# A change to a kernel

A Trainium2 kernel in raw Bass. Each change is traced through the code before it is run; then its result is given, and at the end why.

## The inputs

From the reference program:

~~~python
kernel_name = 'mk_gnn_ffn_d1_gnn_r8_d2da37'
~~~

The reference program's inputs, by name, type and shape:

~~~text
x: float32 [6250, 256]
src: int32 [200000]
dst: int32 [200000]
L0_gnn_W1: float32 [256, 256]
L0_gnn_b1: float32 [256]
L0_gnn_W2: float32 [256, 256]
L0_gnn_b2: float32 [256]
L0_gnn_W3: float32 [256, 256]
L0_gnn_b3: float32 [256]
L0_ffn_attention_mask: float32 [8, 1, 1, 512]
L0_ffn_wr: float32 [256, 1]
L0_ffn_br: float32 [1]
L0_ffn_w1: float32 [256, 1024]
L0_ffn_b1: float32 [1024]
L0_ffn_w2: float32 [1024, 256]
L0_ffn_b2: float32 [256]
~~~

## The kernel

This version passes the check below. Parts that the changes do not touch are left out, as marked.

~~~python
from contextlib import ExitStack
import math
import numpy as np
import concourse.bass as bass
from concourse import mybir
ALU = mybir.AluOpType
ACT = mybir.ActivationFunctionType
AX = mybir.AxisListType
F32 = mybir.dt.float32
F16 = mybir.dt.float16
I32 = mybir.dt.int32
RED = bass.bass_isa.ReduceOp
P = 128
D = 256
HALVES = D // P
N = 6250
TILES = -(-N // P)
NP = TILES * P
LAST = N - (TILES - 1) * P
E = 200000
EJ = 13
ET = P * EJ
ETILES = -(-E // P)
W = 8
WC = W * TILES
WINDOWS = NP // W
WCOLS = -(-WINDOWS // P)
WTAIL = WINDOWS - (WCOLS - 1) * P
BLK = 448
BLOCKS = NP // BLK
PAIRS = BLOCKS // 2
PAIR_TILES = 2 * BLK // P
MIDDLE = PAIR_TILES // 2
PAIR_W = 2 * W
BW = BLK // PAIR_W
BWIN = BLK // W
HW = P // W // 2
# ... lines 38 to 44 stand in the diff
MARGIN = 3.9
HID = 4 * D
HM = HID // P
KEEP = max(1, int(0.5 * N)) - 1
ASCALE = 0.25
EPS = 1e-5
BN = 6
EARLY = 4
LAG = 2
PIECES = (0, 1, 3, 7, 14, 21, 28, 35, 42)
def quota(w):
    reach = [math.sqrt(min(d, N) / N) for d in (w * W, w * W + W)]
    n = E * (reach[1] - reach[0])
    return max(1, math.ceil((n + MARGIN * math.sqrt(n)) / P))
QUOTA = [quota(w) for w in range(WINDOWS)]
CH = -(-sum(QUOTA) // P)
QUOTA[-1] += CH * P - sum(QUOTA)
STEPS = CH * P
FIRST = [sum(QUOTA[:w]) for w in range(WINDOWS + 1)]
WINDOW_OF = [w for w in range(WINDOWS) for _ in range(QUOTA[w])]
RUNS = [(w, next((v for v in range(w, WINDOWS) if QUOTA[v] != QUOTA[w]), WINDOWS))
        for w in range(WINDOWS) if w == 0 or QUOTA[w] != QUOTA[w - 1]]
def build(nc, x, dst_rows, edges, gw, gb, wr, br, w1, b1, w2, b2, out):
    ctx = ExitStack()
    with ctx:
        def sb(name, shape, dt):
            return ctx.enter_context(nc.sbuf_tensor(name, shape, dt))
        def sem(name):
            return ctx.enter_context(nc.semaphore(name))
        adj = nc.dram_tensor("adj", (BLOCKS, P, TILES * BLK), F16, kind="Internal").ap()
        dinv_dram = nc.dram_tensor("dinv_dram", (TILES, P), F32, kind="Internal").ap()
        turned_xn = nc.dram_tensor("turned_xn", (PAIRS, P, 2 * BLK * HALVES), F32, kind="Internal").ap()
        big_a = sb("big_a", [P, TILES * D], F32)
# ... lines 78 to 84 stand in the diff
        dinv_col = root_col[:, PAIR_TILES:PAIR_TILES + TILES]
        ident = sb("ident", [P, P], F32)
        ones = sb("ones", [P, P], F32)
        ones16 = sb("ones16", [P, P], F16)
        peaks = sb("peaks", [P, TILES], F32)
        route = sb("route", [P, TILES], F32)
        gw_sb = sb("gw_sb", [P, 3, HALVES, D], F32)
        gb_sb = sb("gb_sb", [P, 3, HALVES], F32)
        b2_b, b1_sb, br_b = sb("b2_b", [P, D], F32), sb("b1_sb", [P, HM], F32), sb("br_b", [P, 1], F32)
        wr_b = sb("wr_b", [P, D], F32)
        small = sb("small", [P, 16], F32)
        smalli = sb("smalli", [P, 8], I32)
        hh = big_a[:].bitcast(F16).rearrange("p (q n) -> p q n", q=2)
        blocks16 = [big_a[:].bitcast(F16)[:, 0:TILES * BLK].rearrange("p (s d) -> p s d", s=TILES),
                    big_b[:].rearrange("p (s d) -> p s d", s=TILES)]
        chunk = big_b[:].rearrange("p (c k d) -> p c k d", c=CHUNKS, k=KC)
        build_adjacency(nc, sem, dst_rows, edges, x, adj, big_a, big_b, row_space, root_col, feat_all, ident, ones, ones16,
                        gw, gb, wr, br, b1, b2, gw_sb, gb_sb, b1_sb, wr_b, br_b, b2_b, small, blocks16)
        for l in range(3):
            layer(nc, sem, l, adj, feat, hh, chunk, row_space, dinv_row, dinv_col, gw_sb, gb_sb, small, smalli, peaks, ident,
                  dinv_dram, x, wr_b, route, turned_xn)
        finish(nc, sem, feat, big_a, big_b, ones, small, smalli, route, turned_xn, br_b, w1, b1_sb, w2, b2_b, out)
def build_adjacency(nc, sem, dst_rows, edges, x, adj, big_a, big_b, row_space, root_col, feat_all, ident, ones, ones16,
                    gw, gb, wr, br, b1, b2, gw_sb, gb_sb, b1_sb, wr_b, br_b, b2_b, small, blocks16):
    with ExitStack() as ctx:
        def sb(name, shape, dt):
            return ctx.enter_context(nc.sbuf_tensor(name, shape, dt))
        def ps(name, shape, dt):
            return ctx.enter_context(nc.psum_tensor(name, shape, dt))
        def carve(area, at, n):
            at[0] += n
            return area[:, at[0] - n:at[0]]
        at_a, at_b, at_r = [0], [0], [0]
        rows = carve(big_a, at_a, ET)
        larger = carve(big_a, at_a, EJ * WINDOWS // 2).bitcast(F16).rearrange("p (j w) -> p j w", j=EJ)
        window_i = carve(big_a, at_a, STEPS).bitcast(I32)
        iota_i = carve(big_a, at_a, WC).bitcast(I32)
        thr_i = carve(big_a, at_a, WINDOWS).bitcast(I32)
        later = big_b[:].bitcast(F32)
        offset_i = carve(later, at_b, STEPS).bitcast(I32)
        offset_f = carve(later, at_b, STEPS)
        spans = [(c, k) for c in range(CH) for k in range(WINDOW_OF[c * P] // P, WINDOW_OF[c * P + P - 1] // P + 1)]
        pick = carve(later, at_b, len(spans) * P).rearrange("p (i s) -> p i s", s=P)
        thr16 = carve(later, at_b, WINDOWS // 2).bitcast(F16)
        lo_row = carve(later, at_b, WINDOWS + 1)
        quota_row = carve(later, at_b, WINDOWS)
        window_f = carve(big_a, at_a, STEPS)
        gathered = feat_all[:, LAG + TILES - CH:LAG + TILES, :]
        found_rows = carve(later, at_b, WCOLS * P).rearrange("p (k e) -> p k e", k=WCOLS)
        running = sb("running", [P, P], F32)
        first_j, per_tile = sb("first_j", [P, EJ], F32), sb("per_tile", [P, EJ], F32)
        before = sb("before", [1, P], F32)
        carry = sb("carry", [P, 1], F32)
        col_i, col_f, thr_col = sb("col_i", [P, WCOLS], I32), sb("col_f", [P, WCOLS], F32), sb("thr_col", [P, WCOLS], F32)
        tile_i, inside, low = sb("tile_i", [P, WCOLS], I32), sb("inside", [P, WCOLS], F32), sb("low", [P, WCOLS], F32)
        step_i, step_w = sb("step_i", [P, CH], I32), sb("step_w", [P, CH], F32)
        part_i = sb("part_i", [P, 1], I32)
        part_f = sb("part_f", [P, 1], F32)
        order = sb("order", [P, 1], F32)
        rounds_f, rounds_i = sb("rounds_f", [1, 4], F32), sb("rounds_i", [1, 2], I32)
        rest = sb("rest", [P, WINDOWS], F32)
        hi_i = sb("hi_i", [P, 2, P], I32)
        key_f, slo_f = sb("key_f", [P, 2, P], F32), sb("slo_f", [P, 2, P], F32)
        more = sb("more", [P, 8], F32)
# ... lines 149 to 158 stand in the diff
        root_pair = sb("root_pair", [P, 2 * BLK], F32)
        moments = sb("moments", [P, 4], F32)
        junk = sb("junk", [P, D], F32)
        total, minus_mean, spread_of, rstd = (moments[:, i:i + 1] for i in range(4))
# ... lines 163 to 169 stand in the diff
        c_init, c_pool, c_dve, weights_in, first_in, rows_in = (sem(n) for n in (
            "c_init", "c_pool", "c_dve", "weights_in", "first_weights_in", "rows_in"))
        p_carry, p_tiles, p_steps, p_order, p_sum, low_out = (sem(n) for n in (
            "p_carry", "p_tiles", "p_steps", "p_order", "p_colsum", "low_out"))
        row_in = [sem(f"row_in{k}") for k in range(WCOLS)]
        pair_in = [sem(f"pair_in{c}") for c in range(CH)]
        chunk_f, chunk_t = sem("chunk_unpacked"), sem("chunk_turned")
        hot, used, evac, deg, degout, free, over, passed = (sem(n) for n in (
            "hot", "used", "evac", "deg", "degout", "free", "over", "passed"))
        stored, x_early, x_late, x_tail, cols, cols_out = (sem(n) for n in (
            "stored", "x_early", "x_late", "x_tail", "cols", "cols_out"))
        moment, l_root, l_cent, l_rec, l_n, l_t, l_o, l_mm, l_h = (sem(n) for n in (
            "moment", "l_root", "l_centred", "l_reciprocal", "l_normed", "l_turned", "l_stationary", "l_product", "l_h"))
        more_step, more_in, more_ready, more_sum, more_out = (sem(n) for n in (
            "more_step", "more_in", "more_hot", "more_sum", "more_out"))
        pw = [ps(f"pw{i}", [P, 2, 512], F32) for i in range(2)]
        pd, pc, px, ph = (ps(n, [P, 512], F32) for n in ("degrees", "roots_by_node", "turned_x", "product"))
        chunk_ps = pc[:, 256:512].rearrange("p (r s) -> p r s", r=2)
        by_rows = pw[0][:, 0, :]
        counted = pw[0][:, 1, 0:WCOLS]
        offsets = pw[0][:, 1, 64:64 + CH]
        own_window = pw[0][:, 1, 128:128 + CH]
        colsum = px
        disorder = pc[:, 200:201]
# ... lines 194 to 200 stand in the diff
                def done(ins, name=None):
                    steps["all"] += 1
                    if name:
                        steps[name] = steps["all"]
                    ins.then_inc(c_dve, 1)
                    dve.wait_ge(c_dve, steps["all"])
                done(dve.memset(ones[:], 1.0))
                done(dve.memset(zeros16[:], 0.0))
                done(dve.memset(ones16[:], 1.0), "ones")
                dve.wait_ge(c_pool, 2)
                done(dve.tensor_copy(thr16, thr_i))
                done(dve.tensor_copy(col_f[:], col_i[:]))
                done(dve.tensor_scalar(thr_col[:], col_f[:], float(W), None, ALU.mult))
                dve.wait_ge(rows_in, 16)
                done(dve.tensor_reduce(per_tile[:], rows.rearrange("p (j e) -> p j e", j=EJ), AX.X, ALU.max))
                done(dve.tensor_tensor_scan(first_j[:], per_tile[:], per_tile[:], -1.0, ALU.max, ALU.max), "row ends")
                dve.wait_ge(c_init, 2)
                done(dve.tensor_copy(diagonal[:], ident[:, 0:W]))
                done(dve.memset(before[:, 0:1], -1.0))
                dve.wait_ge(p_carry, 1)
                done(dve.tensor_tensor_scan(before[:, 1:P], by_rows[0:1, 0:P - 1], ident[0:1, 1:P], -1.0, ALU.max,
                                            ALU.max), "before")
                dve.wait_ge(p_carry, 2)
                done(dve.tensor_copy(carry[:], by_rows[:, 128:129]))
                done(dve.tensor_scalar(per_tile[:], first_j[:], carry[:], None, ALU.max))
                for j in range(EJ):
                    done(dve.tensor_scalar(larger[:, j, :], thr16, per_tile[:, j:j + 1], None, ALU.is_gt),
                         f"larger {j}")
                dve.wait_ge(c_pool, TABLES)
                done(dve.tensor_copy(window_f[0:1], window_i[0:1]))
                done(dve.tensor_copy(offset_f[0:1], offset_i[0:1]), "rows of steps")
                dve.wait_ge(p_tiles, 1)
                done(dve.tensor_copy(tile_i[:], counted), "tile of each window")
                falls = larger[:].rearrange("p j w -> p (j w)").bitcast(F32)[:, 0:ET - 1]
                done(dve.tensor_tensor(falls, rows[:, 0:ET - 1], rows[:, 1:ET], ALU.is_gt))
                done(dve.tensor_reduce(order[:], falls, AX.X, ALU.max))
                done(dve.tensor_tensor(carry[:], carry[:], rows[:, 0:1], ALU.is_gt))
                done(dve.tensor_tensor(order[:], order[:], carry[:], ALU.max), "order")
                dve.wait_ge(first_in, 16)
                done(dve.scalar_tensor_tensor(absw[:], gw_sb[:, 0], -1.0, gw_sb[:, 0], ALU.mult, ALU.max), "magnitudes")
                for i, (c, k) in enumerate(spans):
# ... lines 242 to 248 stand in the diff
                    dve.wait_ge(row_in[k], 16)
                    done(dve.tensor_tensor_scan(running[0:n], found_rows[0:n, k], found_rows[0:n, k], -1.0, ALU.max, ALU.max))
                    done(dve.tensor_scalar(running[0:n], running[0:n], thr_col[0:n, k:k + 1], 0.0, ALU.is_lt, ALU.add,
                                           accum_out=inside[0:n, k:k + 1]))
                done(dve.scalar_tensor_tensor(low[:], counted, float(P), inside[:], ALU.mult, ALU.add), "low")
                dve.wait_ge(p_steps, 1)
                done(dve.tensor_scalar(step_i[:], offsets, float(E), None, ALU.min), "edge of each step")
                done(dve.tensor_scalar(step_w[:], own_window, float(W), None, ALU.mult))
                def unpack(c):
                    par = c % 2
                    pairs = gathered[:, c, :].bitcast(I32).rearrange("p (e i) -> p i e", i=2)
                    dve.wait_ge(pair_in[c], 16)
                    if c >= 2:
                        dve.wait_ge(chunk_t, c - 1)
                    done(dve.tensor_scalar(hi_i[:, par], pairs[:, 1], 7, None, ALU.arith_shift_right))
                    done(dve.tensor_scalar(key_f[:, par], pairs[:, 0], step_w[:, c:c + 1], float(TILES), ALU.subtract,
                                           ALU.mult))
                    done(dve.tensor_tensor(key_f[:, par], key_f[:, par], hi_i[:, par], ALU.add))
                    done(dve.scalar_tensor_tensor(slo_f[:, par], hi_i[:, par], float(-P), pairs[:, 1], ALU.mult, ALU.add),
                         f"unpacked {c}")
                def settle(c):
                    s = slice(c * P, c * P + P)
                    dve.wait_ge(chunk_t, c + 1)
                    done(dve.tensor_copy(key[:, s], chunk_ps[:, 0]))
                    done(dve.tensor_copy(slo[:, s], chunk_ps[:, 1]), f"settled {c}")
# ... lines 274 to 286 stand in the diff
                    done(dve.tensor_scalar(small[:, 1:2], small[:, 1:2], 1.01 * D ** 0.5, None, ALU.mult), "bound")
                    dve.wait_ge(low_out, 32)
                    dve.wait_ge(c_pool, TABLES + 6 + len(RUNS))
                    done(dve.memset(lo_row[:, WINDOWS:WINDOWS + 1], float(E)))
                    done(dve.tensor_copy(part_f[:], part_i[:]))
                    done(dve.tensor_tensor(rest[:], lo_row[:, 1:WINDOWS + 1], lo_row[:, 0:WINDOWS], ALU.subtract))
                    done(dve.tensor_tensor(rest[:], rest[:], quota_row, ALU.subtract))
                    done(dve.tensor_reduce(rounds_f[:, 0:1], rest[0:1], AX.X, ALU.max))
                    done(dve.tensor_scalar(rounds_f[:, 0:1], rounds_f[:, 0:1], 0.0, float(P - 1), ALU.max, ALU.add))
                    done(dve.tensor_copy(rounds_i[:, 0:1], rounds_f[:, 0:1]))
                    done(dve.tensor_scalar(rounds_i[:, 0:1], rounds_i[:, 0:1], 7, None, ALU.arith_shift_right))
                    done(dve.tensor_copy(rounds_f[:, 0:1], rounds_i[:, 0:1]))
                    dve.wait_ge(p_order, 1)
                    done(dve.tensor_scalar(rounds_f[:, 1:2], disorder[0:1], 0.0, float(ETILES), ALU.is_gt, ALU.mult))
                    done(dve.tensor_tensor(rounds_f[:, 0:1], rounds_f[:, 0:1], rounds_f[:, 1:2], ALU.max))
                    done(dve.tensor_scalar(rounds_f[:, 1:2], rounds_f[:, 0:1], 1.0, float(BWIN - 1), ALU.min, ALU.mult))
                    done(dve.tensor_scalar(rounds_f[:, 1:2], rounds_f[:, 1:2], 1.0, None, ALU.add))
                    done(dve.tensor_scalar(rounds_f[:, 0:1], rounds_f[:, 0:1], 1.0, None, ALU.max))
                    done(dve.tensor_copy(rounds_i[:], rounds_f[:, 0:2]))
                    done(dve.tensor_tensor(rest[:], lo_row[:, 0:WINDOWS], quota_row, ALU.add))
                    done(dve.tensor_scalar(rest[:], rest[:], part_f[:], None, ALU.add), "rounds")
                unpack(0)
                unpack(1)
                settle(0)
                j = 0
                for g in range(TILES):
                    for u in range(HW * 2):
                        w = g * HW * 2 + u
# ... lines 315 to 322 stand in the diff
                        if w == HW:
                            count_rounds()
                    dve.wait_ge(l_root, g + 1)
                    dve.reciprocal(rstd, rstd).then_inc(l_rec, 1)
                dve.wait_ge(weights_in, 144)
            @block.tensor
            def _(pe):
                def turn_chunk(c):
                    pe.wait_ge(c_dve, steps[f"unpacked {c}"])
                    if c:
                        pe.wait_ge(c_dve, steps[f"settled {c - 1}"])
                    pe.transpose(chunk_ps[:, 0], key_f[:, c % 2], ident[:])
                    pe.transpose(chunk_ps[:, 1], slo_f[:, c % 2], ident[:]).then_inc(chunk_t, 1)
                def window(w):
                    v, h = w // 2, w % 2
                    bank = pw[v % 2][:, h, 0:WC]
                    group, u = w // (2 * HW), w % (2 * HW)
                    if h == 0 and v >= 2:
                        pe.wait_ge(evac, v - 1)
                    pe.matmul(bank.rearrange("p (d s) -> p s d", s=TILES)[:, group, :],
# ... lines 343 to 352 stand in the diff
                def overflow(b, again, inner, n):
                    if b:
                        pe.wait_ge(degout, b)
                    if b > 1:
                        pe.wait_ge(cols_out, b // 2)
                    with pe.Fori(0, again):
                        with pe.Fori(0, inner):
                            pe.reg_add(n, n, 1)
                            pe.wait_ge(more_ready, pe.snap(n))
                            pe.sem_inc(passed, 1)
                            pe.matmul(pd[:, 0:WC], more_hot[:, WC:WC + P], more_hot[:, 0:WC], start=True,
                                      stop=True, skip_group_check=True).then_inc(more_sum, 1)
                def by_node():
                    for i in range(PAIR_TILES):
                        mm = pe.matmul(pd[:, i:i + 1], root_pair[:, i * P:(i + 1) * P], ident[:, 0:1], start=True,
                                       stop=True, skip_group_check=True)
                    mm.then_inc(cols, 1)
                def turn(g):
                    pe.wait_ge(l_n, g + 1)
                    for f in range(HALVES):
                        mm = pe.transpose(px[:, f * P:(f + 1) * P], normed[:, f * P:(f + 1) * P], ident[:])
                    mm.then_inc(l_t, 1)
                def product(g):
                    pe.wait_ge(l_o, g + 1)
                    pe.wait_ge(l_h, g + 1)
                    for f in range(HALVES):
                        mm = pe.matmul(ph[:, 0:D], turned[:, f * P:(f + 1) * P], gw_sb[:, 0, f, :], start=f == 0,
                                       stop=f == HALVES - 1)
                    mm.then_inc(l_mm, 1)
                def degrees(b, k0):
                    if k0 == 0:
                        pe.wait_ge(evac, b * BW + BW)
                        pe.wait_ge(over, b + 1)
                        if b:
                            pe.wait_ge(degout, b)
                    for k in range(k0 * KC, k0 * KC + KC):
                        mm = pe.matmul(pd[:, 0:BLK], ones16[:], blocks16[b % 2][:, k, :], start=k == 0, stop=k == TILES - 1,
                                       skip_group_check=True)
                    mm.then_inc(deg, 1)
                pe.wait_ge(c_init, 2)
                pe.wait_ge(c_dve, steps["row ends"])
                pe.matmul(by_rows[0:1, 0:P], first_j[:, EJ - 1:EJ], ident[:], start=True, stop=True).then_inc(p_carry, 1)
                pe.wait_ge(c_dve, steps["before"])
                pe.matmul(by_rows[:, P:P + 1], before[:], ones[0:1, 0:1], start=True, stop=True).then_inc(p_carry, 1)
                pe.matmul(counted, zeros16[:, 0:P], zeros16[:, 0:WCOLS], start=True, stop=False, skip_group_check=True)
                for j in range(EJ):
                    pe.wait_ge(c_dve, steps[f"larger {j}"])
                    for k in range(WCOLS):
                        n = P if k < WCOLS - 1 else WTAIL
                        mm = pe.matmul(counted[0:n, k:k + 1], larger[:, j, k * P:k * P + n], ones16[:, 0:1], start=False,
                                       stop=j == EJ - 1, skip_group_check=True)
                mm.then_inc(p_tiles, 1)
                pe.wait_ge(c_dve, steps["order"])
                pe.matmul(disorder, ones[:], order[:], start=True, stop=True, skip_group_check=True).then_inc(p_order, 1)
                pe.wait_ge(c_dve, steps["magnitudes"])
                for f in range(HALVES):
                    mm = pe.matmul(colsum[:, 0:D], ones[:], absw[:, f], start=f == 0, stop=f == HALVES - 1)
                mm.then_inc(p_sum, 1)
                pe.wait_ge(c_dve, steps["low"])
                for c in range(CH):
                    s = slice(c * P, c * P + P)
                    pe.matmul(own_window[:, c:c + 1], window_f[0:1, s], ones[0:1, 0:1], start=True, stop=True,
                              skip_group_check=True)
                    pe.matmul(offsets[:, c:c + 1], offset_f[0:1, s], ones[0:1, 0:1], start=True, stop=False,
                              skip_group_check=True)
                    mine = [(i, k) for i, (e, k) in enumerate(spans) if e == c]
                    for i, k in mine:
                        mm = pe.matmul(offsets[:, c:c + 1], pick[:, i], low[:, k:k + 1], start=False, stop=i == mine[-1][0],
                                       skip_group_check=True)
                mm.then_inc(p_steps, 1)
                turn_chunk(0)
                turn_chunk(1)
                again, inner, n = (pe.alloc_register(r) for r in ("rounds_left", "windows_left", "windows_summed"))
                pe.reg_mov(n, 0)
                pe.matmul(ph[:, 0:D], zeros16[:, 0:P], zeros16[:], start=True, stop=True).then_inc(l_mm, 1)
                pe.wait_ge(c_pool, TABLES + 5)
                for half in range(2 * TILES):
                    g, b, at = half // 2, half // BHALVES, half % BHALVES
                    for w in range(half * HW, half * HW + HW):
                        window(w)
# ... lines 433 to 443 left out
                    if half == 0:
                        pe.wait_ge(c_dve, steps["bound"])
# ... lines 446 to 454 left out
            def _(act):
# ... lines 456 to 483 left out
                def out_windows(half, between):
                    g = half // 2
                    for u in range(HG):
# ... lines 487 to 490 left out
                        act.wait_ge(used, FIRST[2 * v + 2])
                        act.activation(blocks16[b % 2][:, :, at * PAIR_W:at * PAIR_W + PAIR_W]
                                       .rearrange("p s (h d) -> p s h d", h=2),
                                       pw[v % 2][:, :, 0:WC].rearrange("p h (d s) -> p s h d", s=TILES), ACT.Copy,
# ... lines 495 to 504 left out
                def overflow():
                    with act.Fori(0, again):
                        with act.Fori(0, inner):
# ... lines 508 to 510 left out
                            act.activation(more_sums[:], pd[:, 0:WC].rearrange("p (d s) -> p s d", s=TILES), ACT.Copy,
# ... lines 512 to 533 left out
            def _(pool):
# ... lines 535 to 540 left out
                pool.iota(iota_i, pattern=[[1, WC]], base=0, channel_multiplier=0).then_inc(c_pool, 1)
                for a, b in RUNS:
                    q = QUOTA[a]
                    s = slice(FIRST[a], FIRST[b])
# ... lines 545 to 558 left out
                pool.wait_ge(c_dve, steps["tile of each window"])
# ... lines 560 to 573 left out
                def each(ins):
                    ins.then_inc(more_step, 1)
# ... lines 576 to 579 left out
                for b in range(BLOCKS):
                    blk = blocks16[b % 2]
                    each(pool.memset(start_of, 0.0))
                    with pool.Fori(0, again):
                        each(pool.memset(base_of, float(b * BWIN * WC)))
                        with pool.Fori(0, inner) as u:
# ... lines 586 to 594 left out
                            each(pool.tensor_scalar(high_part, node, 1.0 / P, -0.5 + 0.5 / P, ALU.mult, ALU.add))
                            each(pool.tensor_scalar(high_part, high_part, 1.5 * 2.0 ** 23, None, ALU.add))
                            each(pool.tensor_scalar(high_part, high_part, -1.5 * 2.0 ** 23, None, ALU.add))
                            each(pool.tensor_scalar(low_part, high_part, -float(P), node, ALU.mult, ALU.add))
                            each(pool.tensor_scalar(node, edge, float(TILES), base_of, ALU.mult, ALU.subtract))
                            each(pool.tensor_tensor(node, node, high_part, ALU.add))
                            each(pool.tensor_scalar(more_hot[:, 0:WC], iota16[:], node, None, ALU.is_equal))
                            each(pool.tensor_scalar(more_hot[:, WC:WC + P], iota16[:, 0:P], low_part, None, ALU.is_equal))
# ... lines 603 to 608 left out
                            each(pool.tensor_scalar(base_of, base_of, float(WC), None, ALU.add))
# ... lines 610 to 612 left out
            def _(sp):
# ... lines 614 to 622 left out
                with nc.allow_non_contiguous_dma(reason="small vectors"):
                    sp.dma_start(b1_sb[:], b1.rearrange("(m p) -> p m", p=P)).then_inc(s, 16)
                    sp.dma_start(wr_b[:], wr.rearrange("d o -> o d").broadcast_to([P, D])).then_inc(s, 16)
                sp.dma_start(br_b[:], br.rearrange("(o d) -> o d", o=1).broadcast_to([P, 1])).then_inc(s, 16)
                sp.dma_start(b2_b[:], b2.rearrange("(o d) -> o d", o=1).broadcast_to([P, D])).then_inc(s, 16)
# ... lines 628 to 660 left out
                sp.dma_start(lo_row[:, 0:WINDOWS], lo_dram.rearrange("(o k) p -> o (k p)", o=1)[:, 0:WINDOWS]
                             .broadcast_to([P, WINDOWS])).then_inc(low_out, 16)
# ... lines 663 to 666 left out
def layer(nc, sem, l, adj, feat, hh, chunk, row_space, dinv_row, dinv_col, gw_sb, gb_sb, small, smalli, peaks, ident,
          dinv_dram, x, wr_b, route, turned_xn):
    last = l == 2
    with ExitStack() as ctx:
        def sb(name, shape):
            return ctx.enter_context(nc.sbuf_tensor(f"{name}{l}", shape, F32))
# ... lines 673 to 682 left out
        pmax, amax, scale, unscale = (small[:, i:i + 1] for i in range(4))
# ... lines 684 to 689 left out
        if last:
            xp = [ps(f"turn{i}_") for i in range(2)]
            junk = row_space[:, NP + 2 * BLK * HALVES:NP + 2 * BLK * HALVES + D]
# ... lines 693 to 695 left out
            xt = row_space[:, NP:NP + HALVES * PAIR_TILES * P].rearrange("p (f n) -> p f n", f=HALVES)
            x_in, x_pad, own, root, n_t, n_o, n_st, x_free = (sem(n) for n in (
                "x_in", "x_pad", "own", "root", "xn_turned", "xn_out", "xn_stored", "xt_free"))
        OWN = 4 * PAIR_TILES + 3
        with nc.Block() as block:
            @block.sync
            def _(sp):
# ... lines 703 to 719 left out
                if l == 0:
# ... lines 721 to 723 left out
                    sp.dma_start(dinv_row, dinv_dram.rearrange("(o t) p -> o (t p)", o=1).broadcast_to([P, NP])).then_inc(d_row, 16)
# ... lines 725 to 744 left out
            def _(pe):
# ... lines 746 to 777 left out
                def turn_xn(p):
                    pe.wait_ge(own, p * OWN + 3 * PAIR_TILES + 2 + 1)
# ... lines 780 to 807 left out
            def _(dve):
# ... lines 809 to 816 left out
                else:
                    dve.tensor_reduce(pmax, peaks[:], AX.X, ALU.max).then_inc(m_v, 1)
# ... lines 819 to 823 left out
                dve.tensor_scalar(scale.bitcast(I32), expo, -1.0, float((127 + 127 + 13) << 23), ALU.mult,
                                  ALU.add).then_inc(m_v, 1)
                dve.tensor_scalar(unscale, expo.bitcast(F32), 2.0 ** -13 / ASCALE, None, ALU.mult).then_inc(m_v, 1)
                dve.wait_ge(m_v, 5)
                if l == 0:
                    dve.tensor_scalar(factor[:], dinv_col, scale, None, ALU.mult).then_inc(m_v, 1)
                    dve.wait_ge(m_v, 6)
                    with dve.Fori(0, PAIRS) as q:
                        for i in range(PAIR_TILES):
                            t = dve.snap(q * PAIR_TILES + i)
                            dve.wait_ge(m_hi, t + 1)
                            dve.scalar_tensor_tensor(hh[:, 1, bass.ds(t * D, D)], h32[:, bass.ds(t * D, D)],
                                                     factor[:, bass.ds(t, 1)], hh[:, 0, bass.ds(t * D, D)], ALU.mult,
                                                     ALU.subtract).then_inc(m_lo, 1)
                    dve.wait_ge(d_row, 32)
                else:
                    for i, t0 in enumerate(PIECES):
                        dve.wait_ge(m_hi, i + 1)
                        s = slice(t0 * D, (PIECES + (TILES,))[i + 1] * D)
                        dve.scalar_tensor_tensor(hh[:, 1, s], h32[:, s], scale, hh[:, 0, s], ALU.mult,
                                                 ALU.subtract).then_inc(m_lo, 1)
                if last:
                    dve.sem_inc(own, 1)
                    dve.wait_ge(m_lo, len(PIECES))
                    dve.memset(feat[:, TILES - 1, :], 0.0).then_inc(x_pad, 1)
                def scaled(b, par):
                    dve.wait_ge(a_used, b * CHUNKS + CHUNKS)
                    for f in range(HALVES):
                        dve.wait_ge(a_out, b * HALVES + f + 1)
                        dve.tensor_tensor(tmp[:, f], ap[par][f][:, 0:BLK], dinv_row[:, bass.ds(b * BLK, BLK)],
                                          ALU.mult).then_inc(a_scaled, 1)
                def next_h(p):
                    for i in range(PAIR_TILES):
                        t = p * PAIR_TILES + i if isinstance(p, int) else dve.snap(p * PAIR_TILES + i)
                        dve.wait_ge(g_mm, t + 2)
                        dve.tensor_reduce(peaks[:, bass.ds(t, 1)], hp[i % 2][:, 0:D], AX.X, ALU.max,
                                          apply_absolute_value=True).then_inc(g_peak, 1)
                        dve.tensor_scalar(feat[:, bass.ds(t, 1), :].rearrange("p o d -> p (o d)"), hp[i % 2][:, 0:D],
                                          dinv_col[:, bass.ds(t, 1)], None, ALU.mult).then_inc(g_h, 1)
                def next_x(p):
# ... lines 864 to 871 left out
                    for i in range(PAIR_TILES):
                        t = p * PAIR_TILES + i if isinstance(p, int) else dve.snap(p * PAIR_TILES + i)
                        dve.bn_stats(stats[:, i, :], feat[:, bass.ds(t, 1), :].rearrange("p o d -> p (o d)")).then_inc(own, 1)
                    dve.wait_ge(own, p * OWN + PAIR_TILES + base)
                    dve.sem_inc(a_passed, 1)
                    for i in range(PAIR_TILES):
                        dve.bn_aggr(aggr[:, i, :], stats[:, i, :]).then_inc(own, 1)
                    dve.wait_ge(own, p * OWN + 2 * PAIR_TILES + base)
                    dve.tensor_scalar(rstd[:], aggr[:, :, 1], EPS, None, ALU.add).then_inc(own, 1)
                    dve.wait_ge(root, p + 1)
                    dve.reciprocal(rstd[:], rstd[:]).then_inc(own, 1)
                    dve.wait_ge(own, p * OWN + 2 * PAIR_TILES + 2 + base)
                    dve.wait_ge(n_t, p * PAIR_TILES + 1)
                    for i in range(PAIR_TILES):
                        t = p * PAIR_TILES + i if isinstance(p, int) else dve.snap(p * PAIR_TILES + i)
                        dve.tensor_scalar(xn[:, i], feat[:, bass.ds(t, 1), :].rearrange("p o d -> p (o d)"),
                                          aggr[:, i, 0:1], rstd[:, i:i + 1], ALU.subtract, ALU.mult).then_inc(own, 1)
                    for i in range(PAIR_TILES):
                        t = p * PAIR_TILES + i if isinstance(p, int) else dve.snap(p * PAIR_TILES + i)
                        dve.wait_ge(own, p * OWN + 3 * PAIR_TILES + 2 + i + base)
                        dve.scalar_tensor_tensor(junk, xn[:, i], 1.0, wr_b[:], ALU.mult, ALU.mult,
                                                 accum_out=route[:, bass.ds(t, 1)]).then_inc(own, 1)
                    seven = feat[:, bass.ds(p * PAIR_TILES, PAIR_TILES), :]
                    dve.tensor_tensor(seven, seven, xn[:], ALU.add).then_inc(own, 1)
                    dve.wait_ge(own, p * OWN + OWN + base)
# ... lines 897 to 908 left out
            def _(act):
# ... lines 910 to 923 left out
                else:
                    for i, t0 in enumerate(PIECES):
                        s = slice(t0 * D, (PIECES + (TILES,))[i + 1] * D)
# ... lines 927 to 934 left out
                def root_of(p):
                    act.wait_ge(own, p * OWN + 2 * PAIR_TILES + 1 + 1)
# ... lines 937 to 968 left out
def finish(nc, sem, nodes, big_a, big_b, ones, small, smalli, route, turned_xn, br_b, w1, b1_sb, w2, b2_b, out):
    with ExitStack() as ctx:
        def sb(name, shape, dt=F32):
            return ctx.enter_context(nc.sbuf_tensor(name, shape, dt))
# ... lines 973 to 982 left out
        part, greater, room = (small[:, i:i + 1] for i in (8, 9, 10))
        bound, tried, flip = (smalli[:, i:i + 1] for i in (1, 2, 3))
# ... lines 985 to 992 left out
        with nc.Block() as block:
# ... lines 994 to 1020 left out
            def _(dve):
                def done(ins, name=None):
                    steps["all"] += 1
                    if name:
                        steps[name] = steps["all"]
                    ins.then_inc(s_v, 1)
                    dve.wait_ge(s_v, steps["all"])
# ... lines 1028 to 1030 left out
                done(dve.tensor_scalar(zeros[:], real[:], -1.0, 3.4e38, ALU.add, ALU.mult))
                done(dve.tensor_tensor(score[:], route[:], real[:], ALU.mult))
                done(dve.tensor_tensor(score[:], score[:], zeros[:], ALU.add))
                done(dve.memset(zeros[:], 0.0))
                for r in range(32):
                    if r == 0:
                        ins = dve.tensor_scalar(flags[:], score[:], 0.0, 0.0, ALU.is_ge, ALU.add, accum_out=part)
                    else:
                        done(dve.tensor_scalar(tried, bound, 1 << (31 - r), None, ALU.bitwise_xor))
                        ins = dve.tensor_scalar(flags[:], score[:], tried.bitcast(F32), 0.0, ALU.is_ge, ALU.add,
                                                accum_out=part)
                    ins.then_inc(s_part, 1)
                    dve.wait_ge(s_count, r + 1)
                    if r == 0:
                        done(dve.tensor_scalar(bound, count[:, 0:1], float(KEEP), -1.0, ALU.is_ge, ALU.add))
                    else:
                        done(dve.tensor_scalar(flip, count[:, 0:1], float(KEEP), float(1 << (31 - r)), ALU.is_ge, ALU.mult))
                        done(dve.tensor_tensor(bound, bound, flip, ALU.bitwise_xor))
                edge = bound.bitcast(F32)
                done(dve.tensor_scalar(tie[:], score[:], edge, None, ALU.is_equal), "ties")
# ... lines 1051 to 1053 left out
                done(dve.tensor_scalar(room, counts[:, 128:129], -1.0, float(KEEP), ALU.mult, ALU.add))
# ... lines 1055 to 1058 left out
                done(dve.scalar_tensor_tensor(tie[:], ahead[:], room, tie[:], ALU.is_lt, ALU.mult))
                done(dve.tensor_tensor(chosen[:], chosen[:], tie[:], ALU.add))
                done(dve.tensor_tensor(gate[:], chosen[:], route[:], ALU.mult))
                with dve.Fori(0, PAIRS) as c:
                    for i in range(PAIR_TILES):
# ... lines 1064 to 1068 left out
                        dve.scalar_tensor_tensor(tile, summed[:, i % 2], gate[:, bass.ds(t, 1)], tile, ALU.mult,
# ... lines 1070 to 1150 left out
~~~

## The check

Each version is built for the chip and then run in the instruction-level simulator with its race detector on. The run must end, and the outputs must be finite and agree with the reference within bounds. A version can fail by a data race, a semaphore race, a deadlock, NaN or inf, wrong values, a read of memory that it has not written, or a refusal by the build. The simulator fills memory that was never written with NaN and refuses most reads of bytes that still belong to an earlier tile.

## Change 1, to the kernel above

~~~diff
--- before.py
+++ after.py
@@ -38,7 +38,8 @@
 HG = HW // 2
 HALF = HG * PAIR_W
 BHALVES = BLK // HALF
-RING = 6
+RING = 3
+TOGETHER = 4
 KC = 7
 CHUNKS = TILES // KC
 PAD = 8191
@@ -78,7 +79,7 @@
         big_b = sb("big_b", [P, TILES * BLK], F16)
         feat_all = sb("feat", [P, LAG + TILES, D], F32)
         feat = feat_all[:, LAG:LAG + TILES, :]
-        row_space = sb("row_space", [P, max(STEPS + STEPS // 2 + RING * (WC + P) + (PAIR_TILES + 2) * D,
+        row_space = sb("row_space", [P, max(STEPS + RING * TOGETHER * (WC + P) // 2 + (PAIR_TILES + 2) * D,
                                             NP + 2 * BLK * HALVES + D)], F32)
         dinv_row = row_space[:, 0:NP]
         root_col = sb("root_col", [P, PAIR_TILES + TILES], F32)
@@ -149,10 +150,12 @@
         more_i = sb("more_i", [P, 4], I32)
         more_hot = sb("more_hot", [P, WC + P], F16)
         more_sums = sb("more_sums", [P, TILES, W], F16)
-        key = carve(row_space, at_r, STEPS)
+        key = carve(row_space, at_r, STEPS // 2).bitcast(F16)
         slo = carve(row_space, at_r, STEPS // 2).bitcast(F16)
-        ohi = carve(row_space, at_r, RING * WC).bitcast(F16).rearrange("p (r i n) -> p r i n", r=RING, i=2)
-        olo = carve(row_space, at_r, RING * P).bitcast(F16).rearrange("p (r n i) -> p r n i", r=RING, i=2)
+        ohi = carve(row_space, at_r, RING * TOGETHER * WC // 2).bitcast(F16).rearrange("p (r n i) -> p r n i", r=RING,
+                                                                                       i=TOGETHER)
+        olo = carve(row_space, at_r, RING * TOGETHER * P // 2).bitcast(F16).rearrange("p (r n i) -> p r n i", r=RING,
+                                                                                      i=TOGETHER)
         xs = carve(row_space, at_r, PAIR_TILES * D).rearrange("p (t d) -> p t d", t=PAIR_TILES)
         normed = carve(row_space, at_r, D)
         turned = carve(row_space, at_r, D)
@@ -163,7 +166,7 @@
         eps_sb = sb("eps", [P, 1], F32)
         absw = sb("absw", [P, HALVES, D], F32)
         iota16 = sb("iota16", [P, WC], F16)
-        iota_two = sb("iota_two", [P, P, 2], F16)
+        iota_many = sb("iota_many", [P, WC, TOGETHER], F16)
         diagonal = sb("diagonal", [P, W], F16)
         zeros16 = sb("zeros16", [P, D], F16)
         place = sb("place", [P, 2 * P - W], F16)
@@ -194,7 +197,7 @@
         TABLES = 3 + 2 * len(RUNS)
         steps = {"all": 0}
         def pairs_done(window):
-            return (FIRST[window + 1] - 1) // 2 + 1
+            return (FIRST[window + 1] - 1) // TOGETHER + 1
         with nc.Block() as block:
             @block.vector
             def _(dve):
@@ -242,7 +245,7 @@
                     done(dve.tensor_scalar(pick[:, i, :], window_i[:, c * P:c * P + P], col_f[:, k:k + 1], None,
                                            ALU.is_equal))
                 done(dve.tensor_copy(iota16[:], iota_i))
-                done(dve.tensor_copy(iota_two[:], iota_i[:, 0:P].unsqueeze(2).broadcast_to([P, P, 2])))
+                done(dve.tensor_copy(iota_many[:], iota_i[:, 0:WC].unsqueeze(2).broadcast_to([P, WC, TOGETHER])))
                 done(dve.memset(inside[:], 0.0))
                 for k in range(WCOLS):
                     n = P if k < WCOLS - 1 else WTAIL
@@ -274,13 +277,12 @@
                 def one_hots(j):
                     r = j % RING
                     if j >= RING:
-                        dve.wait_ge(used, 2 * (j - RING + 1))
-                    dve.tensor_tensor(olo[:, r], iota_two[:], slo[:, 2 * j:2 * j + 2].unsqueeze(1).broadcast_to([P, P, 2]),
-                                      ALU.is_equal)
-                    for i in range(2):
-                        s = 2 * j + i
-                        ins = dve.tensor_scalar(ohi[:, r, i], iota16[:], key[:, s:s + 1], None, ALU.is_equal)
-                    ins.then_inc(hot, 1)
+                        dve.wait_ge(used, TOGETHER * (j - RING + 1))
+                    own = slice(TOGETHER * j, TOGETHER * (j + 1))
+                    dve.tensor_tensor(olo[:, r], iota_many[:, 0:P],
+                                      slo[:, own].unsqueeze(1).broadcast_to([P, P, TOGETHER]), ALU.is_equal)
+                    dve.tensor_tensor(ohi[:, r], iota_many[:], key[:, own].unsqueeze(1).broadcast_to([P, WC, TOGETHER]),
+                                      ALU.is_equal).then_inc(hot, 1)
                 def count_rounds():
                     dve.wait_ge(p_sum, 1)
                     done(dve.tensor_reduce(small[:, 1:2], colsum[:, 0:D], AX.X, ALU.max))
@@ -315,8 +317,8 @@
                         while j < pairs_done(w):
                             one_hots(j)
                             j += 1
-                            if j % (P // 2) == 0 and j < STEPS // 2:
-                                c = 2 * j // P
+                            if j % (P // TOGETHER) == 0 and j < STEPS // TOGETHER:
+                                c = TOGETHER * j // P
                                 settle(c)
                                 if c + 1 < CH:
                                     unpack(c + 1)
@@ -343,10 +345,10 @@
                               place[:, P - W - u * W:2 * P - W - u * W], diagonal[:], start=True, stop=False,
                               skip_group_check=True)
                     for s in range(FIRST[w], FIRST[w + 1]):
-                        j, i = s // 2, s % 2
+                        j, i = s // TOGETHER, s % TOGETHER
                         if i == 0 or s == FIRST[w]:
                             pe.wait_ge(hot, j + 1)
-                        pe.matmul(bank, olo[:, j % RING, :, i], ohi[:, j % RING, i], start=False,
+                        pe.matmul(bank, olo[:, j % RING, :, i], ohi[:, j % RING, :, i], start=False,
                                   stop=s == FIRST[w + 1] - 1, skip_group_check=True).then_inc(used, 1)
                         if s % P == P - 1 and s // P + 2 < CH:
                             turn_chunk(s // P + 2)
~~~

### Trace

1. The diff, hunk by hunk.
 - Constants: `RING` goes from 6 to 3; `TOGETHER = 4` is new. A slot now holds 4 steps instead of 2.
 - `row_space`: the width formula changes.
 - Carves: `key` becomes F16 over `STEPS // 2` words. `ohi` and `olo` become `[P, 3, n, 4]` F16.
 - `iota_two [P, P, 2]` becomes `iota_many [P, WC, 4]` F16.
 - `pairs_done` divides by 4.
 - The copy that fills the iota now fills `iota_many`.
 - `one_hots`: the wait on `used` is `TOGETHER * (j - RING + 1)`. Two `tensor_tensor` instructions replace one plus two `tensor_scalar`, and `hot` rises on the second.
 - DVE loop: the chunk boundary is `j % 32 == 0`, with `c = 4 * j // P`.
 - PE `window`: `j, i = s // 4, s % 4`, and the moving operand is `ohi[:, j % RING, :, i]`.

2. Sizes. TILES = 49, WC = 392, HW = 128 // 8 // 2 = 8, WINDOWS = 784. STEPS is a multiple of 128, so 4 divides it. Carves in `row_space`: `STEPS` + 12 * 520 / 2 = 3120 + 9 * 256 = 2304 words. With STEPS near 2304 that is 7728, below the other arm, 6272 + 1792 + 256 = 8320. The old first arm was 3456 + 3120 + 2304 = 8880. So `row_space` falls by about 2240 bytes per partition while `iota_many` adds 3136 - 512 = 2624. Net growth is about 0.4 KiB, and the total cannot be formed from the printed lines.

3. New operands. `iota_many[:, 0:P]` is [P, 128, 4]. `slo[:, own].unsqueeze(1).broadcast_to([P, P, 4])` matches it. `olo[:, r]` is [P, 128, 4], and `ohi[:, r]` is [P, 392, 4] against `iota_many[:]`. All are in SBUF and start at partition 0. PE reads 392 moving columns with step 4, within 512. `iota_many` is written under `done(...)`, which waits on `c_dve`, before the first `one_hots`. The shapes and that write are in order.

4. Is `key` in F16 still exact? An edge in its window gives (0..7) * 49 + (0..48), so 0..391, exact in F16. A following window's edge gives 392 or more, and rounding cannot bring that down to 391. A row carrying dst = `PAD` = 8191 would give at least (8191 - 6264) * 49 = 94423, above F16's maximum, so possibly inf in `key`. As arithmetic the equality test would still give 0, but the check can also fail by an inf. The lines using `PAD` are left out, so this stays a possibility. Such rows would lie at the end of the edge list, in the last chunks.

5. Slot reuse. `one_hots(j)` with j = 3 waits for `used` >= 4, meaning steps 0..3 have completed, and those are exactly slot 0's readers. Matmuls complete in program order, and the increment sits on each matmul. For j = 40 it needs 152, covering group 37, the same slot (40 % 3 = 1 and 37 % 3 = 1). No race on the ring.

6. Chunks. At j = 32 the loop runs `settle(1)` before group 32 reads steps 128..131. `settle(1)` waits for `chunk_t` >= 2, which the opening `turn_chunk(1)` supplies after "settled 0". `unpack(2)` follows, and PE's `turn_chunk(2)` comes after step 127. That order holds.

7. Does the coarser wait on `used` still fit every point where PE stops for DVE? PE's loop runs `for w in range(half * HW, half * HW + HW): window(w)` and then, at half 0, `pe.wait_ge(c_dve, steps["bound"])`. "bound" is issued in `count_rounds`, which DVE calls at `if w == HW`, after the `while j < pairs_done(w)` of window 8. So DVE must finish all groups touching window 8 while PE has done windows 0..7 only. The counts are needed.

8. Quotas: n = 7155.42 * (sqrt(w+1) - sqrt(w)), quota = ceil((n + 3.9 sqrt n) / 128).
 - w0: 7155.4 + 329.9 = 7485.3, /128 = 58.48, 59
 - w1: 2963.9 + 212.3, 24.81, 25
 - w2: 2274.3 + 186.0, 19.22, 20
 - w3: 1917.3 + 170.8, 16.31, 17
 - w4: 1689.2 + 160.3, 14.45, 15
 - w5: 1527.1 + 152.4, 13.12, 14
 - w6: 1404.3 + 146.2, 12.11, 13
 - w7: 1307.1 + 141.0, 11.31, 12
 - w8: 1227.7 + 136.7, 10.66, 11
 FIRST[8] = 59+25+20+17+15+14+13+12 = 175 and FIRST[9] = 186. None is near a rounding edge.

9. The old code at window 8: `pairs_done(8)` = 185 // 2 + 1 = 93, last j = 92, wait for `used` >= 2 * (92 - 6 + 1) = 174. PE gives 175, so it passed with one step to spare.

10. The new code: `pairs_done(8)` = 185 // 4 + 1 = 47, last j = 46, wait for `used` >= 4 * (46 - 3 + 1) = 176. PE has issued steps 0..174, so `used` stops at 175. The 176th increment belongs to step 175, the first of window 8, issued in half 1, after the wait on "bound". DVE stands at `dve.wait_ge(used, 176)` before `count_rounds`. PE stands at `pe.wait_ge(c_dve, steps["bound"])`. Neither moves.

11. Could another line open the cycle? The printed `used` increments are one per step matmul; the `place`/`diagonal` matmul has none. The DVE loop between `one_hots` and `count_rounds` is printed whole. At j = 46 no chunk boundary intervenes (46 % 32 = 14). PE lines 433 to 443 are left out, but the window loop and the wait's place are printed. PE does reach step 174: it needs `hot` 44, and `one_hots(43)` waits only for 164. The evacuations of windows 0..7 are ACT's `evac`, partly left out, and if they stalled the run would hang as well.

12. Earlier groups: `pairs_done(7)` = 174 // 4 + 1 = 44, last j = 43. j = 44 needs 168 and j = 45 needs 172, both met. Only j = 46 sticks.

13. Weighing. The cycle at j = 46 depends on counts alone, so it occurs on every schedule and falls in window 8. The possible F16 overflow in `key` concerns the last chunks, which are never reached. Space and operands show no fault in the printed lines. The forecast is a deadlock between DVE waiting for `used` 176 and PE waiting for "bound".

Verdict before the run: it deadlocks (chance of passing: 4 in 100).

### Result

The version deadlocked.

~~~text
DeadlockException: Deadlock detected!
simulate(): machine quiescent with 16 timeline(s) still parked — deadlock:
  core 0 I-10672: parked on SemWait { wait: SyncWait { sync_type: semaphore, id: 102, ant_name: Some("c_dve"), wait_mode: sem_ge_imm, wait_value: Some(113), wait_reg: None }, receive_overhead_ns: 8 }
  core 0 I-12834: parked on SemWait { wait: SyncWait { sync_type: semaphore, id: 141, ant_name: Some("evac"), wait_mode: sem_ge_reg, wait_value: None, wait_reg: Some("SP_tmp_12831") }, receive_overhead_ns: 0 }
  core 0 I-2784: parked on SemWait { wait: SyncWait { sync_type: semaphore, id: 102, ant_name: Some("c_dve"), wait_mode: sem_ge_imm, wait_value: Some(96), wait_reg: None }, receive_overhead_ns: 12 }
  core 0 I-398: parked on SemWait { wait: SyncWait { sync_type: semaphore, id: 140, ant_name: Some("used"), wait_mode: sem_ge_imm, wait_value: Some(176), wait_reg: None }, receive_overhead_ns: 7 }
  core 0 I-8621: parked on SemWait { wait: SyncWait { sync_type: semaphore, id: 140, ant_name: Some("used"), wait_mode: sem_ge_imm, wait_value: Some(197), wait_reg: None }, receive_overhead_ns: 8 }
[cut]
~~~

## Why change 1 failed

Another version passed the same check. Against the failing version:

~~~diff
--- before.py
+++ after.py
@@ -272,7 +272,7 @@
                 def settle(c):
                     s = slice(c * P, c * P + P)
                     dve.wait_ge(chunk_t, c + 1)
-                    done(dve.tensor_copy(key[:, s], chunk_ps[:, 0]))
+                    done(dve.tensor_scalar(key[:, s], chunk_ps[:, 0], -1.0, 1000.0, ALU.max, ALU.min))
                     done(dve.tensor_copy(slo[:, s], chunk_ps[:, 1]), f"settled {c}")
                 def one_hots(j):
                     r = j % RING
@@ -284,9 +284,6 @@
                     dve.tensor_tensor(ohi[:, r], iota_many[:], key[:, own].unsqueeze(1).broadcast_to([P, WC, TOGETHER]),
                                       ALU.is_equal).then_inc(hot, 1)
                 def count_rounds():
-                    dve.wait_ge(p_sum, 1)
-                    done(dve.tensor_reduce(small[:, 1:2], colsum[:, 0:D], AX.X, ALU.max))
-                    done(dve.tensor_scalar(small[:, 1:2], small[:, 1:2], 1.01 * D ** 0.5, None, ALU.mult), "bound")
                     dve.wait_ge(low_out, 32)
                     dve.wait_ge(c_pool, TABLES + 6 + len(RUNS))
                     done(dve.memset(lo_row[:, WINDOWS:WINDOWS + 1], float(E)))
@@ -307,6 +304,9 @@
                     done(dve.tensor_copy(rounds_i[:], rounds_f[:, 0:2]))
                     done(dve.tensor_tensor(rest[:], lo_row[:, 0:WINDOWS], quota_row, ALU.add))
                     done(dve.tensor_scalar(rest[:], rest[:], part_f[:], None, ALU.add), "rounds")
+                dve.wait_ge(p_sum, 1)
+                done(dve.tensor_reduce(small[:, 1:2], colsum[:, 0:D], AX.X, ALU.max))
+                done(dve.tensor_scalar(small[:, 1:2], small[:, 1:2], 1.01 * D ** 0.5, None, ALU.mult), "bound")
                 unpack(0)
                 unpack(1)
                 settle(0)
~~~

DVE and PE wait on each other. Before `count_rounds`, DVE issues every group of window 8. The quotas give FIRST[8] = 175 and FIRST[9] = 186, so the last group is j = 185 // 4 = 46. Its `dve.wait_ge(used, TOGETHER * (j - RING + 1))` asks for 4 * 44 = 176. Windows 0 to 7 supply 175 increments. The next comes from window 8, which PE reaches only after `pe.wait_ge(c_dve, steps["bound"])`, and "bound" was produced inside `count_rounds`.

The message shows `used` at 176 for I-398 and `c_dve` at 96 for I-2784, likely PE. Seventeen `done` calls lead from "bound" to "rounds", and 96 + 17 = 113, the value I-10672 awaits. The parked 197 equals FIRST[10] as the quotas give it (186 + 11).

The repair takes the `p_sum` wait and the two instructions ending in "bound" out of `count_rounds` and puts them before `unpack(0)`. PE can then enter window 8 while DVE waits for 176. This cures the cycle. Before the change, the last group needed 2 * (92 - 6 + 1) = 174, one below 175.

The deciding rule is the code's own counts. A chip would hang too, since neither semaphore can rise.

The trace in hindsight. The forecast was right. Step 10 decided it, on the counts of steps 8 and 9. The parked values 176 and 197 agree with the quotas: 176 is the wait of group 46, and 197 is FIRST[10]. The 197 is ACT's wait for v = 4, so the pairs before it were evacuated and step 11's doubt about `evac` closes. Step 2 rested on an estimated STEPS; the build did go through, so space was no obstacle. Step 4's overflow of `key` rested on left-out lines using `PAD`, and the run stopped before the last chunks, so it stays unsettled (not run). The passing version does not have it: `settle` clamps the value between -1.0 and 1000.0, and neither limit can create a match from an out-of-range value.

To carry over. When a ring is regrouped into fewer, larger slots, recompute its largest reuse wait before each point where the consumer itself waits for something the producer issues later, and compare it with the increments the consumer has given by then.
